# A change to a kernel

A Trainium2 kernel in raw Bass. Each change is traced through the code before it is run; then its result is given, and at the end why.

## The inputs

From the reference program:

~~~python
kernel_name = 'mk_seq_preln_d2_jaxref_r4_e1b466'
~~~

The reference program's inputs, by name, type and shape:

~~~text
L0_attn_x: float32 [1, 2048, 512]
L0_attn_W_xproj: float32 [96, 512]
L0_attn_W_dt: float32 [512, 64]
L0_attn_b_dt: float32 [512]
L0_attn_A_log: float32 [512, 16]
L0_attn_D_param: float32 [512]
L0_ffn_SU_ug: float32 [512]
L0_ffn_SU_dp: float32 [2048]
L0_ffn_Wscale_ug: float32 [4096]
L0_ffn_Wscale_dp: float32 [512]
L0_ffn_W_up: float32 [2048, 512]
L0_ffn_W_gate: float32 [2048, 512]
L0_ffn_W_down: float32 [512, 2048]
L1_attn_W_in: float32 [2048, 512]
L1_attn_conv_w: float32 [1024, 1024]
L1_attn_W_x: float32 [160, 1024]
L1_attn_W_dt: float32 [1024, 128]
L1_attn_b_dt: float32 [1024]
L1_attn_D: float32 [1024]
L1_attn_W_out: float32 [512, 1024]
L1_ffn_gate_w: float32 [64, 512]
L1_ffn_wg: float32 [64, 512, 192]
L1_ffn_wu: float32 [64, 512, 192]
L1_ffn_wd: float32 [64, 192, 512]
~~~

## The kernel

This version passes the check below. Parts that the changes do not touch are left out, as marked.

~~~python
import numpy as np
T, D = 2048, 512
P = 128
CH = 512
NCH = T // CH
TT = CH // P
KT = D // P
NS = 16
R = 64
F0 = 2048
M0 = F0 // P
HALF = M0 // 2
I1 = 1024
M1 = I1 // P
E, TOPK, CAP, FE = 64, 8, 128, 192
# ... lines 16 to 23 left out
HALVES = [(kind, c, part) for c in range(NCH) for kind, part in (("ffn", 0), ("ffn", 1), ("mixer", 0))]
# ... lines 25 to 32 left out
def build(nc, a):
# ... lines 34 to 40 left out
    sem = lambda n: top.enter_context(nc.semaphore(n))
    def wait(eng, s, v):
        if not (isinstance(v, int) and v <= 0):
            eng.wait_ge(s, v)
    def sb(ctx, name, shape, dt=fp32):
        return ctx.enter_context(nc.sbuf_tensor(name, shape, dt))
# ... lines 47 to 49 left out
    class Norm:
        def __init__(self, n, ctx):
# ... lines 52 to 57 left out
            self.xT = sem(n + "_xT")
            self.lo = sem(n + "_lo")
            self.st6 = sb(ctx, n + "_st6", [P, TT, 6])
# ... lines 61 to 66 stand in the diff
        ident = sb(small, "ident", [P, P])
        neghalf = sb(small, "neghalf", [P, TT])
        eps = sb(small, "eps", [P, TT])
        bank = [top.enter_context(nc.psum_tensor(f"bank{i}", [P, 512], fp32)) for i in range(8)]
        def norm_rstd(pool, n, c):
            pool.wait_ge(S_const, 1)
            pool.wait_ge(n.mv, c + 1)
# ... lines 74 to 82 stand in the diff
            xall = sb(A, "xall", [P, NCH, TT, D])
            wxp = sb(A, "wxp", [P, KT, P])
            wdt = sb(A, "wdt", [R, D])
# ... lines 86 to 93 left out
            cs = sb(A, "cs", [P, M2])
            state = sb(A, "state", [P, KT, NS])
            xnt = sb(A, "xnt", [P, 2, D])
# ... lines 97 to 102 stand in the diff
                raw_u = sb(prep_only, "raw_u", [P, 2, 4, 512])
                raw_d = sb(prep_only, "raw_d", [P, 2, M0 * P])
                wsdp = sb(prep_only, "wsdp", [P, D])
# ... lines 106 to 108 left out
            xn2T = sb(A, "xn2T", [P, 2, KT, CH], f32r)
# ... lines 110 to 116 left out
            xT = sb(A, "xT", [P, 2, KT, CH], f32r)
            y = [sb(A, f"y{i}", [P, KT, CH]) for i in range(2)]
            dl = [sb(A, f"dl{i}", [P, KT, CH]) for i in range(2)]
            u = sb(A, "u", [P, KT, CH])
            bx = sb(A, "bx", [P, KT, CH])
            hc = sb(A, "hc", [P, KT, CH])
            with ExitStack() as softplus_only:
                spr = sb(softplus_only, "spr", [P, KT, CH])
                spc = sb(softplus_only, "spc", [P, 2, CH])
            gate = sb(A, "gate", [P, KT, E])
            before_f = sb(A, "before_f", [P, P])
            before = sb(A, "before", [P, P], bf16)
            ones = sb(A, "ones", [P, P], bf16)
            chosen_sum = sb(A, "chosen_sum", [P, E], bf16)
            first_slot = sb(A, "first_slot", [P, E])
# ... lines 132 to 139 left out
            PB, PC, dA, PF = bank[0], bank[1], bank[2:4], bank[4:8]
            HB = bank[0:4]
# ... lines 142 to 144 left out
            S_bf = sem("butterfly"); S_sel = sem("selectors")
            S_su = [sem(f"up_stored{i}") for i in range(4)]; S_sd = [sem(f"down_stored{i}") for i in range(2)]
            S_wx = sem("winx_in"); S_cv = sem("conv_in"); S_pr = [sem("plain_in0"), sem("plain_in1")]
            S_fm = sem("fold_mm"); S_mh = sem("mixer_hi"); S_fl = sem("fold_lo"); S_wl = sem("plain_lo")
            S_ms = [sem("mixer_stored0"), sem("mixer_stored1")]
            S_ring = [sem(f"ring_in{i}") for i in range(RING)]; S_dk = sem("down_block_used")
# ... lines 151 to 157 stand in the diff
            S_g = sem("gate_mm"); S_up = sem("up_mm"); S_th = sem("tanh_done"); S_hg = sem("half_gated")
            S_gt = sem("gated"); S_ah = sem("gated_hi"); S_al = sem("gated_lo")
            S_dm = sem("down_mm"); S_de = sem("down_added"); S_x3 = sem("x3_stored")
# ... lines 161 to 164 left out
            HEAD = 5
            SPAN = 4 * NS
            state_at = lambda c, n, m: HEAD + SPAN * c + 4 * n + m
            DRAIN = HEAD + SPAN * NCH
# ... lines 169 to 182 left out
                spread(quanta[first:first + 2 * PER], range(state_at(c, 5, 0), state_at(c, 14, 1)))
# ... lines 184 to 211 stand in the diff
            LAST = route_at[-1] + 10
            def returned(what, c, i):
                if what == "yT":
                    return S_x1, TT * c + i + 1
                if what == "ffn_T":
                    return n2.lo, TT * c + i + 1
                if what == "mixer_T":
                    return n3.lo, TT * c + i + 1
                if what == "scan_T":
                    return n1.xT, TT * c + i + 1
                if what == "xdbl":
                    return S_h2, c + 1
                return S_rel, KT * c + i + 1
# ... lines 225 to 233 left out
            def tile_of(h, j):
                kind, _, part = HALVES[h]
# ... lines 236 to 239 left out
            def before_half(h):
                kind, c, part = HALVES[h]
# ... lines 242 to 244 left out
            with nc.Block() as block:
                @block.sync
                def _(sp):
# ... lines 248 to 254 left out
                    def load_raw(kind, g):
                        if kind == "d":
                            src = a["wdT"].rearrange("(m p) h -> p m h", p=P)[:, :, P * g:P * g + P]
                            sp.dma_start(rawd.rearrange("p (m h) -> p m h", m=M0), src).then_inc(S_rawd, 16)
                        else:
                            src = a["wgT" if g < 4 else "wuT"].rearrange("(k p) i -> p k i", p=P)[:, :, 512 * (g % 4):512 * (g % 4) + 512]
                            sp.dma_start(raw_u[:, g % 2], src).then_inc(S_raw[g % 2], 16)
                    def store_prep(i, m):
                        g = group_of[i]
                        sp.wait_ge(S_pl, 4 * i + m + 1)
                        if kinds[i] == "u":
                            for part in range(2):
                                dst = gate_up[g // 4, 4 * (g % 4):4 * (g % 4) + 4, :, m, part, :].rearrange("t p c -> p t c")
# ... lines 268 to 359 left out
                    for pos in range(LAST):
# ... lines 361 to 374 left out
                                fill_slots(4 * n, 4)
                        if pos == state_at(3, 0, 0):
                            for c in range(NCH):
                                zero_rows(c)
                        if pos == state_at(3, 8, 0):
                            sp.wait_ge(S_u, NCH)
                            for dst, src in ((gate[:, :, :], a["gateT"].rearrange("(k p) e -> p k e", p=P)), (before_f[:, :], a["before"]),
                                             (first_slot[:, :], a["first_slot"]), (number[:, :], a["number"])):
                                sp.dma_start(dst, src).then_inc(S_sm, 16)
                    sp.wait_ge(S_x3, 16 * NCH)
                    sp.wait_ge(S_fill, 16 * (2 + E // 4 + NCH))
                @block.tensor
                def _(pe):
                    def transposes(n, i, t, b, src):
                        pe.wait_ge(n.xn, i + 1)
                        for k in range(KT):
                            last = nc.tensor.transpose(b[:, k * P:(k + 1) * P], src[:, k * P:(k + 1) * P], ident[:, :])
                        last.then_inc(n.tp, 1)
# ... lines 393 to 396 left out
                    def quantum(h, kind, j):
                        kind_of_half, c, part = HALVES[h]
# ... lines 399 to 460 left out
                    def side(pos):
                        if pos in prep_at:
                            prep(*prep_at[pos])
                        if pos in fold_at:
                            fold(*fold_at[pos])
# ... lines 466 to 479 stand in the diff
                    def y_transposes(c, t, b):
                        pe.wait_ge(S_ya, NS * (c + 1))
                        for k in range(KT):
                            last = nc.tensor.transpose(b[:, k * P:(k + 1) * P], y[c % 2][:, k, t * P:(t + 1) * P], ident[:, :])
                        last.then_inc(S_yT, 1)
                    def xdbl(c, b):
                        pe.wait_ge(n1.xT, TT * c + TT)
                        for k in range(KT):
                            last = nc.tensor.matmul(b[:, :], wxp[:, k, :], y[c % 2][:, k, :], start=(k == 0), stop=(k == KT - 1))
                        last.then_inc(S_xd, 1)
# ... lines 490 to 515 stand in the diff
                        side(1)
                        xdbl(0, HB[0])
                        side(2)
                        for k in range(KT):
                            dt(0, k, HB[(k + 1) % 4])
                        side(3)
                        side(4)
                        pe.wait_ge(S_rel, TT)
# ... lines 524 to 546 stand in the diff
                        else:
                            pe.wait_ge(n4.xT, i)
                        transposes(n4, i, i % TT, HB[0], row[:, i % 2, 0:D])
# ... lines 550 to 590 left out
                def _(act):
# ... lines 592 to 616 left out
                    def side(pos):
# ... lines 618 to 631 left out
                    def evac(n, i, t, b, dst):
                        act.wait_ge(n.tp, i + 1)
                        nc.scalar.activation(dst[:, :, t * P:(t + 1) * P], b[:, :].rearrange("p (k q) -> p k q", k=KT),
                                             ACT.Copy).then_inc(n.xT, 1)
                    def split_x(c, b):
                        act.wait_ge(S_xd, c + 1)
                        nc.scalar.activation(dtr, b[0:R, :], ACT.Copy)
                        nc.scalar.activation(xdr[c % 2][:, :], b[:, :], ACT.Copy).then_inc(S_hi, 1)
                    def softplus_exp(c, k, b):
                        act.wait_ge(S_dt, KT * c + k + 1)
                        nc.scalar.activation(dl[c % 2][:, k, :], b[:, :], ACT.Abs, bias=b_dt[:, k:k + 1]).then_inc(S_abs, 1)
# ... lines 643 to 648 stand in the diff
                        nc.scalar.activation(dl[c % 2][:, :, :], dl[c % 2][:, :, :], ACT.Ln, bias=1.0).then_inc(S_ln, 1)
                    def y_init(c):
                        act.wait_ge(S_u, c + 1)
                        for k in range(KT):
                            last = nc.scalar.activation(y[c % 2][:, k, :], y[c % 2][:, k, :], ACT.Copy, scale=dpar[:, k:k + 1])
                        last.then_inc(S_yi, 1)
                    def decay(c, n, k):
                        i = KT * (NS * c + n) + k
# ... lines 657 to 679 stand in the diff
                        for k in range(KT):
                            softplus_exp(0, k, HB[(k + 1) % 4])
# ... lines 682 to 684 left out
                        y_init(0)
                        decay(0, 0, 0)
                        decay(0, 0, 1)
# ... lines 688 to 702 stand in the diff
                                decay(c, n + 1, 0)
                                decay(c, n + 1, 1)
                            elif c + 1 < NCH:
                                decay(c + 1, 0, 0)
# ... lines 707 to 712 stand in the diff
                    def route_T(i):
                        act.wait_ge(n4.tp, i + 1)
                        wait(act, S_lg, i)
                        nc.scalar.activation(x4T[:, :, :], HB[0][:, :].rearrange("p (k q) -> p k q", k=KT), ACT.Copy).then_inc(n4.xT, 1)
                    act.wait_ge(S_w, 16 * 10)
                    nc.scalar.activation(an[:, :, :], an[:, :, :], ACT.Exp).then_inc(S_an, 1)
# ... lines 719 to 729 stand in the diff
                        for c, t in mixer_T_in_drain:
                            if mixer_T_in_drain[c, t] == pos:
                                evac(n3, TT * c + t, t, HB[t], operand(half_of["mixer", c, 0])[:, 0])
# ... lines 733 to 739 left out
                def _(dve):
                    def stats(n, t, src):
                        nc.vector.bn_stats(n.st6[:, t, :], src[:, t, :]).then_inc(n.bn, 1)
                    def aggregate(n, c):
                        dve.wait_ge(S_const, 1)
                        dve.wait_ge(n.bn, TT * (c + 1))
# ... lines 746 to 756 stand in the diff
                        nc.vector.tensor_tensor(dst[:, 1, :, tok], b[:, :].rearrange("p (k q) -> p k q", k=KT),
                                                dst[:, 0, :, tok].bitcast(fp32), ALU.subtract).then_inc(n.lo, 1)
# ... lines 759 to 795 left out
                    def side(pos):
                        if pos - 1 in prep_at:
                            prep_lo(*prep_at[pos - 1])
                        if pos - 1 in fold_at:
                            fold_lo(*fold_at[pos - 1])
                        for h, kind, j in quanta_at.get(pos - 1, ()):
                            if kind == "up":
                                gated(h, j)
                            elif (kind, j) == ("down", HALF - 1):
                                down_added(h)
# ... lines 806 to 815 stand in the diff
                        nc.vector.tensor_tensor(u[:, :, :], dl[c % 2][:, :, :], y[c % 2][:, :, :], ALU.mult).then_inc(S_u, 1)
                    def x1_added(c, t, b):
                        dve.wait_ge(S_yT, TT * c + t + 1)
# ... lines 819 to 836 stand in the diff
                            stats(n3, t, xall[:, m])
                        aggregate(n3, m)
                    def scan_stats(c):
                        dve.wait_ge(S_x[c], 16)
                        for t in range(TT):
# ... lines 842 to 879 stand in the diff
                    def states(c):
                        for n in range(NS):
                            i = NS * c + n
                            dve.wait_ge(S_bb, i + 1)
                            wait(dve, S_sv, i)
                            wait(dve, S_cm, i)
# ... lines 886 to 892 stand in the diff
                            def scan(k):
                                dve.wait_ge(S_dA, KT * i + k + 1)
                                wait(dve, S_sv, NS * (c - 1) + n + 1)
                                nc.vector.tensor_tensor_scan(bx[:, k, :], dA[k % 2][:, :], bx[:, k, :], state[:, k, n:n + 1],
# ... lines 897 to 903 stand in the diff
                            scan(3)
                            side(state_at(c, n, 2))
                            norms(c, n, 2)
# ... lines 907 to 916 left out
                    def route(i, part):
# ... lines 918 to 920 left out
                        def after(s):
                            dve.wait_ge(S_const, 1)
                            dve.wait_ge(S_r, RS * i + s)
# ... lines 924 to 930 stand in the diff
                            nc.vector.reduce_max(rc[:, 0:1], HB[2][:, 0:E], AX.X).then_inc(S_r, 1)
                            after(1)
                            nc.vector.tensor_scalar(rc[:, 1:2], rc[:, 0:1], -1.0, None, ALU.mult).then_inc(S_r, 1)
# ... lines 934 to 950 left out
                        else:
# ... lines 952 to 964 left out
                            nc.vector.tensor_scalar(top8[:, 2, :], top8[:, 1, :], 0.0, FAR, ALU.is_equal, ALU.mult).then_inc(S_r, 1)
                            after(16)
                            nc.vector.scalar_tensor_tensor(out=idx[:, i % 2, :], in0=top8[:, 1, :], scalar=-1.0, in1=top8[:, 2, :],
# ... lines 968 to 973 stand in the diff
                    dve.wait_ge(S_an, 1)
                    nc.vector.tensor_scalar(an[:, :, :], an[:, :, :], -1.0, None, ALU.mult).then_inc(S_an, 1)
                    nc.vector.tensor_scalar(gsh[:, 0:M0], wsg, 0.5 / D ** 0.5, None, ALU.mult).then_inc(S_cs, 1)
# ... lines 977 to 980 left out
                    nc.vector.tensor_scalar(cs[:, 0:M0], cs[:, 0:M0], 0.5 / (D * F0 ** 0.5), None, ALU.mult).then_inc(S_cs, 1)
                    nc.vector.tensor_scalar(cs[:, M0:M2], cs[:, M0:M2], 0.5, None, ALU.mult).then_inc(S_cs, 1)
                    dve.wait_ge(S_st0, 1)
                    first_head()
                    for c in range(NCH):
                        states(c)
                    dve.wait_ge(S_sm, 16 * 4)
                    nc.vector.memset(ones[:, :], 1.0)
                    nc.vector.memset(chosen_sum[:, :], 0.0)
                    nc.vector.tensor_copy(before[:, :], before_f[:, :]).then_inc(S_bt, 1)
                    for pos in range(DRAIN, LAST):
                        side(pos)
# ... lines 993 to 1001 stand in the diff
                        if pos == DRAIN + 4:
# ... lines 1003 to 1012 stand in the diff
# ... lines 1013 to 1027 left out
                def _(pool):
                    def add(c, n):
# ... lines 1030 to 1041 left out
                    def side(pos):
                        for h, kind, j in quanta_at.get(pos - 2, ()):
                            if kind == "up":
                                gated_lo(h, j)
                    def butterfly(g, part):
# ... lines 1047 to 1067 left out
                    def correction(c, k):
                        pool.wait_ge(S_rs, KT * c + k + 1)
                        pool.wait_ge(S_rel, KT * c + k + 1)
                        nc.gpsimd.tensor_tensor(spc[:, k % 2, :], dl[c % 2][:, k, :], spc[:, k % 2, :], ALU.subtract).then_inc(S_co, 1)
                        pool.wait_ge(S_co, KT * c + k + 1)
                        nc.gpsimd.tensor_tensor(spr[:, k, :], spr[:, k, :], spc[:, k % 2, :], ALU.add).then_inc(S_sp, 1)
                    def softplus_sum(c):
                        pool.wait_ge(S_ln, c + 1)
                        pool.wait_ge(S_sp, KT * (c + 1))
                        nc.gpsimd.tensor_tensor(dl[c % 2][:, :, :], dl[c % 2][:, :, :], spr[:, :, :], ALU.add).then_inc(S_dl, 1)
                    def states(c):
                        for n in range(NS):
                            for m in range(4):
# ... lines 1081 to 1083 left out
                                if c >= 1 and (n, m) == (2, 2):
                                    norm_rstd(pool, n2, c - 1)
# ... lines 1086 to 1101 stand in the diff
                        nc.gpsimd.indirect_dma_start(a["slots"][:, :], bass.IndirectOffsetOnAxis(idx[:, i % 2, k:k + 1], 0),
                                                     row[:, i % 2, :], None, bounds_check=E * P - 1, oob_is_err=False).then_inc(S_sct[i % 2], 16)
                    norm_rstd(pool, n1, 0)
# ... lines 1105 to 1113 stand in the diff
                        side(pos)
                        if pos == DRAIN + 5:
# ... lines 1116 to 1337 left out
~~~

## The check

Each version is built for the chip and then run in the instruction-level simulator with its race detector on. The run must end, and the outputs must be finite and agree with the reference within bounds. A version can fail by a data race, a semaphore race, a deadlock, NaN or inf, wrong values, a read of memory that it has not written, or a refusal by the build. The simulator fills memory that was never written with NaN and refuses most reads of bytes that still belong to an earlier tile.

## Change 1, to the kernel above

~~~diff
--- before.py
+++ after.py
@@ -61,6 +61,10 @@
             self.mvt = sb(ctx, n + "_mvt", [P, TT, 2])
             self.vet = sb(ctx, n + "_vet", [P, TT])
             self.rst = sb(ctx, n + "_rst", [P, TT])
+            self.ngt = sb(ctx, n + "_ngt", [P, TT])
+            self.nbt = sb(ctx, n + "_nbt", [P, TT])
+            self.ng = sem(n + "_ng")
+            self.nb = sem(n + "_nb")
     with top:
         S_const = sem("constants_ready")
         small = top.enter_context(ExitStack())
@@ -74,9 +78,9 @@
             nc.gpsimd.tensor_tensor(n.vet[:, :], n.mvt[:, :, 1], eps[:, :], ALU.add).then_inc(n.ve, 1)
             pool.wait_ge(n.ve, c + 1)
             nc.gpsimd.tensor_tensor(n.rst[:, :], n.vet[:, :], neghalf[:, :], ALU.pow).then_inc(n.rs, 1)
-        def normalize(n, t, dst, src):
-            return nc.vector.tensor_scalar(dst, src[:, t, :], n.mvt[:, t, 0:1], n.rst[:, t:t + 1],
-                                           ALU.subtract, ALU.mult).then_inc(n.xn, 1)
+            pool.wait_ge(n.rs, c + 1)
+            pool.wait_ge(n.ng, c + 1)
+            nc.gpsimd.tensor_tensor(n.nbt[:, :], n.ngt[:, :], n.rst[:, :], ALU.mult).then_inc(n.nb, 1)
         A = ExitStack()
         with A:
             n1, n2, n3, n4 = (Norm(n, A) for n in ("n1", "n2", "n3", "n4"))
@@ -97,6 +101,8 @@
             dtr = xnt[0:R, 0, :]
             xdr = [sb(A, f"xdr{i}", [P, CH], f32r) for i in range(2)]
             th = sb(A, "th", [P, 2, CH])
+            one = sb(A, "one", [P, 1])
+            minus_one = sb(A, "minus_one", [P, 1])
             with ExitStack() as prep_only:
                 staged_u = sb(prep_only, "staged_u", [P, 2, 4, 512], f32r)
                 staged_d = sb(prep_only, "staged_d", [P, 2, 2, 512], f32r)
@@ -151,7 +157,7 @@
             S_an = sem("decay_rates"); S_cs = sem("scales_ready"); S_st0 = sem("state_zeroed")
             S_xd = sem("xdbl_mm"); S_hi = sem("xdbl_hi"); S_h2 = sem("xdbl_split"); S_dt = sem("dt_mm")
             S_abs = sem("sp_abs"); S_exp = sem("sp_exp"); S_ln = sem("sp_ln"); S_rel = sem("sp_relu")
-            S_sp = sem("sp_corrected"); S_rs = sem("sp_rounded"); S_co = sem("sp_rest"); S_dl = sem("delta_ready"); S_u = sem("u_ready"); S_yi = sem("y_init")
+            S_sp = sem("sp_corrected"); S_ro = sem("sp_one_added"); S_rs = sem("sp_rounded"); S_co = sem("sp_rest"); S_dl = sem("delta_ready"); S_u = sem("u_ready"); S_yi = sem("y_init")
             S_bb = sem("b_bcast"); S_cb = sem("c_bcast"); S_dA = sem("dA_ready"); S_bm = sem("bx_made")
             S_sc = sem("scanned"); S_sv = sem("state_saved"); S_cm = sem("h_weighted"); S_ya = sem("y_added")
             S_yT = sem("y_transposed"); S_x1 = sem("x1_made")
@@ -184,28 +190,29 @@
             spread(quanta[-4 * PER:-PER], range(DRAIN + 2, DRAIN + 2 + 3 * PER))
             spread(quanta[-PER:], range(DRAIN + 6 + 3 * PER, DRAIN + 6 + 4 * PER))
             END = DRAIN + 6 + 4 * PER
-            kinds = ["u", "u", "d"] * 4
+            kinds = [w for w in "duuuduuuduud"]
             group_of = [kinds[:i].count(kinds[i]) for i in range(len(kinds))]
             prep_places = list(range(1, HEAD)) + [state_at(0, n, m) for n in range(11) for m in range(4)]
             prep_at = {place: (i // 4, i % 4) for i, place in enumerate(prep_places)}
             fold_at = {state_at(0, 12 + m, 1): (0, m) for m in range(KT)} | {state_at(1, 1 + m, 1): (1, m) for m in range(KT)}
             FOLDS, PLAINS = 2 * KT, 2 * M1
             plain_at = {state_at(1, 5, 1) + 3 * i // 2: i for i in range(PLAINS)}
-            borrow_at = {}
+            borrowed_b, borrowed_c = {}, {}
             for c in range(NCH):
                 for t in range(TT):
+                    bank_of = borrowed_b if t % 2 else borrowed_c
                     if c >= 1:
-                        borrow_at[state_at(c, 1 + t // 2, t % 2)] = ("yT", c - 1, t)
-                        borrow_at[state_at(c, 3 + t // 2, t % 2)] = ("ffn_T", c - 1, t)
+                        bank_of[c, 1 + t // 2] = ("yT", c - 1, t)
+                        bank_of[c, 3 + t // 2] = ("ffn_T", c - 1, t)
                         if t < 2:
-                            borrow_at[state_at(c, 15, t)] = ("mixer_T", c - 1, t)
+                            bank_of[c, 15] = ("mixer_T", c - 1, t)
                     if c >= 2 and t >= 2:
-                        borrow_at[state_at(c, 0, t - 2)] = ("mixer_T", c - 2, t)
+                        bank_of[c, 0] = ("mixer_T", c - 2, t)
                     if c + 1 < NCH:
-                        borrow_at[state_at(c, 5 + t // 2, t % 2)] = ("scan_T", c + 1, t)
-                        borrow_at[state_at(c, 9 + t, 0)] = ("dt", c + 1, t)
+                        bank_of[c, 5 + t // 2] = ("scan_T", c + 1, t)
+                        bank_of[c, 9 + t // 2] = ("dt", c + 1, t)
                 if c + 1 < NCH:
-                    borrow_at[state_at(c, 7, 0)] = ("xdbl", c + 1, 0)
+                    borrowed_c[c, 7] = ("xdbl", c + 1, 0)
             mixer_T_in_drain = {(2, 2): DRAIN, (2, 3): DRAIN + 1, (3, 0): DRAIN + 4 + 3 * PER, (3, 1): DRAIN + 4 + 3 * PER,
                                 (3, 2): DRAIN + 5 + 3 * PER, (3, 3): DRAIN + 5 + 3 * PER}
             route_at = [DRAIN + 12 + 5 * i for i in range(12)] + [END + 1 + 3 * i for i in range(4)]
@@ -466,14 +473,16 @@
                         for q in quanta_at.get(pos, ()):
                             quantum(*q)
                     def bcast_b(c, n):
+                        if n and (c, n - 1) in borrowed_b:
+                            pe.wait_ge(*returned(*borrowed_b[c, n - 1]))
+                        if n == 0 and (c - 1, NS - 1) in borrowed_b:
+                            pe.wait_ge(*returned(*borrowed_b[c - 1, NS - 1]))
                         wait(pe, S_bm, NS * c + n)
                         nc.tensor.matmul(PB[:, :], sel[:, n:n + 1].to_broadcast([P, P]), xdr[c % 2][:, :],
                                          start=True, stop=True).then_inc(S_bb, 1)
                     def bcast_c(c, n):
-                        for m in (1, 0):
-                            if state_at(c, n, m) in borrow_at:
-                                pe.wait_ge(*returned(*borrow_at[state_at(c, n, m)]))
-                                break
+                        if (c, n) in borrowed_c:
+                            pe.wait_ge(*returned(*borrowed_c[c, n]))
                         wait(pe, S_cm, NS * c + n)
                         nc.tensor.matmul(PC[:, :], sel[:, NS + n:NS + n + 1].to_broadcast([P, P]), xdr[c % 2][:, :],
                                          start=True, stop=True).then_inc(S_cb, 1)
@@ -490,26 +499,27 @@
                     def dt(c, k, b):
                         pe.wait_ge(S_h2, c + 1)
                         nc.tensor.matmul(b[:, :], wdt[:, k * P:(k + 1) * P], dtr, start=True, stop=True).then_inc(S_dt, 1)
-                    def borrowed(c, n, m):
-                        if state_at(c, n, m) not in borrow_at:
-                            return
-                        what, b, i = borrow_at[state_at(c, n, m)]
-                        if m and state_at(c, n, 0) in borrow_at:
-                            pe.wait_ge(*returned(*borrow_at[state_at(c, n, 0)]))
-                        else:
-                            wait(pe, S_cm, NS * c + n)
-                        if what == "yT":
-                            y_transposes(b, i, PC)
-                        elif what == "ffn_T":
-                            transposes(n2, TT * b + i, i, PC, xnt[:, i % 2, :])
-                        elif what == "mixer_T":
-                            transposes(n3, TT * b + i, i, PC, xnt[:, i % 2, :])
-                        elif what == "scan_T":
-                            transposes(n1, TT * b + i, i, PC, xnt[:, i % 2, :])
-                        elif what == "xdbl":
-                            xdbl(b, PC)
-                        else:
-                            dt(b, i, PC)
+                    def borrowed(c, n):
+                        for b, lent in ((PC, borrowed_c), (PB, borrowed_b)):
+                            if (c, n) not in lent:
+                                continue
+                            what, of, i = lent[c, n]
+                            if b is PC:
+                                wait(pe, S_cm, NS * c + n)
+                            else:
+                                pe.wait_ge(S_bm, NS * c + n + 1)
+                            if what == "yT":
+                                y_transposes(of, i, b)
+                            elif what == "ffn_T":
+                                transposes(n2, TT * of + i, i, b, xnt[:, i % 2, :])
+                            elif what == "mixer_T":
+                                transposes(n3, TT * of + i, i, b, spr[:, i, :])
+                            elif what == "scan_T":
+                                transposes(n1, TT * of + i, i, b, xnt[:, i % 2, :])
+                            elif what == "xdbl":
+                                xdbl(of, b)
+                            else:
+                                dt(of, i, b)
                     def first_head():
                         for t in range(TT):
                             transposes(n1, t, t, HB[t], xnt[:, t % 2, :])
@@ -524,23 +534,25 @@
                         bcast_b(0, 0)
                     def states(c):
                         for n in range(NS):
-                            borrowed(c, n, 0)
                             side(state_at(c, n, 0))
-                            borrowed(c, n, 1)
+                            borrowed(c, n)
+                            if (c, n) not in borrowed_c:
+                                bcast_c(c, n)
                             side(state_at(c, n, 1))
-                            bcast_c(c, n)
+                            side(state_at(c, n, 2))
+                            if (c, n) in borrowed_c:
+                                bcast_c(c, n)
                             if n + 1 < NS:
                                 bcast_b(c, n + 1)
                             elif c + 1 < NCH:
                                 bcast_b(c + 1, 0)
-                            side(state_at(c, n, 2))
                             side(state_at(c, n, 3))
                     def mixer_T(c, t):
                         if c == 2:
                             pe.wait_ge(S_cm, NS * NCH)
                         else:
                             pe.wait_ge(S_r, RS * 3 * TT)
-                        transposes(n3, TT * c + t, t, HB[t], xnt[:, t % 2, :])
+                        transposes(n3, TT * c + t, t, HB[t], spr[:, t, :])
                     def route_T(i):
                         if i == 0:
                             pe.wait_ge(n2.lo, TT * NCH)
@@ -643,6 +655,12 @@
                         nc.scalar.activation(spr[:, k, :], b[:, :], ACT.Relu, bias=b_dt[:, k:k + 1]).then_inc(S_rel, 1)
                         act.wait_ge(S_abs, KT * c + k + 1)
                         nc.scalar.activation(dl[c % 2][:, k, :], dl[c % 2][:, k, :], ACT.Exp, scale=-1.0).then_inc(S_exp, 1)
+                    def rounded_sum(c, k):
+                        act.wait_ge(S_exp, KT * c + k + 1)
+                        wait(act, S_sp, KT * c + k - 1)
+                        nc.scalar.activation(spc[:, k % 2, :], dl[c % 2][:, k, :], ACT.Identity, bias=one[:, 0:1]).then_inc(S_ro, 1)
+                        act.wait_ge(S_ro, KT * (c - 1) + k + 1)
+                        nc.scalar.activation(spc[:, k % 2, :], spc[:, k % 2, :], ACT.Identity, bias=minus_one[:, 0:1]).then_inc(S_rs, 1)
                     def softplus_ln(c):
                         act.wait_ge(S_exp, KT * (c + 1))
                         act.wait_ge(S_sp, KT * (c + 1))
@@ -657,23 +675,46 @@
                         act.wait_ge(S_dl, c + 1)
                         wait(act, S_sc, i - 1)
                         nc.scalar.activation(dA[k % 2][:, :], dl[c % 2][:, k, :], ACT.Exp, scale=an[:, k, n:n + 1]).then_inc(S_dA, 1)
-                    def borrowed(pos):
-                        if pos not in borrow_at:
-                            return
-                        what, c, i = borrow_at[pos]
-                        if what == "ffn_T":
-                            evac(n2, TT * c + i, i, PC, xn2T[:, 0])
-                        elif what == "mixer_T":
-                            evac(n3, TT * c + i, i, PC, xT[:, 0])
-                        elif what == "scan_T":
-                            evac(n1, TT * c + i, i, PC, y[c % 2])
-                        elif what == "xdbl":
-                            split_x(c, PC)
-                        elif what == "dt":
-                            softplus_exp(c, i, PC)
+                    def borrowed(c, n):
+                        for b, lent in ((PC, borrowed_c), (PB, borrowed_b)):
+                            if (c, n) not in lent:
+                                continue
+                            what, of, i = lent[c, n]
+                            if what == "ffn_T":
+                                evac(n2, TT * of + i, i, b, xn2T[:, 0])
+                            elif what == "mixer_T":
+                                evac(n3, TT * of + i, i, b, xT[:, 0])
+                            elif what == "scan_T":
+                                evac(n1, TT * of + i, i, b, y[of % 2])
+                            elif what == "xdbl":
+                                split_x(of, b)
+                            elif what == "dt":
+                                softplus_exp(of, i, b)
+                    def normed(n, c, t, dst):
+                        act.wait_ge(n.nb, c + 1)
+                        nc.scalar.activation(dst, xall[:, c, t, :], ACT.Identity, bias=n.nbt[:, t:t + 1],
+                                             scale=n.rst[:, t:t + 1]).then_inc(n.xn, 1)
+                    def norms(c, n, m):
+                        if c >= 1:
+                            if (n, m) in ((2, 3), (3, 2)):
+                                for t in ((0, 1) if n == 2 else (2, 3)):
+                                    wait(act, n2.tp, TT * (c - 1) + t - 1 if n == 3 else 0)
+                                    normed(n2, c - 1, t, xnt[:, t % 2, :])
+                            if (n, m) == (14, 3):
+                                for t in range(TT):
+                                    normed(n3, c - 1, t, spr[:, t, :])
+                        if c + 1 < NCH and (n, m) in ((4, 3), (5, 2)):
+                            for t in ((0, 1) if n == 4 else (2, 3)):
+                                wait(act, n2.tp, TT * c)
+                                wait(act, n1.tp, TT * (c + 1) + t - 1 if n == 5 else 0)
+                                normed(n1, c + 1, t, xnt[:, t % 2, :])
                     def first_head():
                         for t in range(TT):
-                            evac(n1, t, t, HB[t], y[0])
+                            wait(act, n1.tp, t - 1)
+                            normed(n1, 0, t, xnt[:, t % 2, :])
+                            if t >= 1:
+                                evac(n1, t - 1, t - 1, HB[t - 1], y[0])
+                        evac(n1, TT - 1, TT - 1, HB[TT - 1], y[0])
                         side(1)
                         split_x(0, HB[0])
                         side(2)
@@ -688,15 +729,20 @@
                     def states(c):
                         for n in range(NS):
                             i = NS * c + n
-                            borrowed(state_at(c, n, 0))
                             side(state_at(c, n, 0))
                             decay(c, n, 2)
                             decay(c, n, 3)
-                            borrowed(state_at(c, n, 1))
+                            norms(c, n, 0)
+                            borrowed(c, n)
                             side(state_at(c, n, 1))
-                            if n == 13 and c + 1 < NCH:
+                            norms(c, n, 1)
+                            if n in (9, 10) and c + 1 < NCH:
+                                rounded_sum(c + 1, 2 * n - 18)
+                                rounded_sum(c + 1, 2 * n - 17)
+                            if n == 12 and c + 1 < NCH:
                                 softplus_ln(c + 1)
                             side(state_at(c, n, 2))
+                            norms(c, n, 2)
                             act.wait_ge(S_sc, KT * (i + 1))
                             nc.scalar.activation(state[:, :, n:n + 1], bx[:, :, CH - 1:CH], ACT.Copy).then_inc(S_sv, 1)
                             if n + 1 < NS:
@@ -707,6 +753,7 @@
                                 decay(c + 1, 0, 1)
                                 y_init(c + 1)
                             side(state_at(c, n, 3))
+                            norms(c, n, 3)
                     def route_exp(i):
                         act.wait_ge(S_r, RS * i + 2)
                         nc.scalar.activation(rt[:, 0, :], HB[2][:, 0:E], ACT.Exp, bias=rc[:, 1:2], accum_out=rc[:, 2:3]).then_inc(S_ex, 1)
@@ -719,11 +766,19 @@
                     nc.scalar.activation(sel[:, :], self32[:, :], ACT.Copy).then_inc(S_sel, 1)
                     act.wait_ge(S_an, 2)
                     act.wait_ge(S_cs, 5)
+                    act.wait_ge(S_const, 1)
                     first_head()
                     for c in range(NCH):
                         states(c)
                     for pos in range(DRAIN, LAST):
                         side(pos)
+                        if pos in (DRAIN + 6, DRAIN + 8):
+                            for t in range(pos - DRAIN - 6, pos - DRAIN - 4):
+                                wait(act, n2.tp, TT * (NCH - 1) + t - 1 if t >= 2 else 0)
+                                normed(n2, NCH - 1, t, xnt[:, t % 2, :])
+                        if pos == mixer_T_in_drain[3, 0] - 1:
+                            for t in range(TT):
+                                normed(n3, NCH - 1, t, spr[:, t, :])
                         if pos in (DRAIN + 7, DRAIN + 9):
                             for t in range(pos - DRAIN - 7, pos - DRAIN - 5):
                                 evac(n2, TT * (NCH - 1) + t, t, HB[t], xn2T[:, 0])
@@ -746,11 +801,8 @@
                         for t in range(TT):
                             last = nc.vector.bn_aggr(n.mvt[:, t, :], n.st6[:, t, :])
                         last.then_inc(n.mv, 1)
-                    def normed(n, c, t, src):
-                        dve.wait_ge(n.rs, c + 1)
-                        if t >= 2:
-                            dve.wait_ge(n.tp, TT * c + t - 1)
-                        normalize(n, t, xnt[:, t % 2, :], src)
+                        dve.wait_ge(n.mv, c + 1)
+                        nc.vector.tensor_scalar(n.ngt[:, :], n.mvt[:, :, 0], -1.0, None, ALU.mult).then_inc(n.ng, 1)
                     def split_lo(n, i, t, b, dst):
                         dve.wait_ge(n.xT, i + 1)
                         tok = slice(t * P, (t + 1) * P)
@@ -806,10 +858,19 @@
                     def split_x_lo(c, b):
                         dve.wait_ge(S_hi, c + 1)
                         nc.vector.tensor_tensor(xdr[c % 2][96:P, :], b[96:P, :], xdr[c % 2][96:P, :].bitcast(fp32), ALU.subtract).then_inc(S_h2, 1)
-                    def rounded_sum(c, k):
-                        dve.wait_ge(S_exp, KT * c + k + 1)
-                        wait(dve, S_sp, KT * c + k - 1)
-                        nc.vector.tensor_scalar(spc[:, k % 2, :], dl[c % 2][:, k, :], 1.0, 1.0, ALU.add, ALU.subtract).then_inc(S_rs, 1)
+                    def first_softplus():
+                        for k in range(KT):
+                            dve.wait_ge(S_exp, k + 1)
+                            dve.wait_ge(S_rel, k + 1)
+                            wait(dve, S_sp, k - 1)
+                            nc.vector.tensor_scalar(spc[:, k % 2, :], dl[0][:, k, :], 1.0, 1.0, ALU.add, ALU.subtract).then_inc(S_rs, 1)
+                            dve.wait_ge(S_rs, k + 1)
+                            nc.vector.tensor_tensor(spc[:, k % 2, :], dl[0][:, k, :], spc[:, k % 2, :], ALU.subtract).then_inc(S_co, 1)
+                            dve.wait_ge(S_co, k + 1)
+                            nc.vector.tensor_tensor(spr[:, k, :], spr[:, k, :], spc[:, k % 2, :], ALU.add).then_inc(S_sp, 1)
+                        dve.wait_ge(S_ln, 1)
+                        dve.wait_ge(S_sp, KT)
+                        nc.vector.tensor_tensor(dl[0][:, :, :], dl[0][:, :, :], spr[:, :, :], ALU.add).then_inc(S_dl, 1)
                     def delta_x(c):
                         dve.wait_ge(S_dl, c + 1)
                         dve.wait_ge(n1.xT, TT * (c + 1))
@@ -819,18 +880,19 @@
                         nc.vector.tensor_tensor(xall[:, c, t, :], xall[:, c, t, :], b[:, :], ALU.add).then_inc(S_x1, 1)
                         dve.wait_ge(S_x1, TT * c + t + 1)
                         stats(n2, t, xall[:, c])
-                    def borrowed(pos):
-                        if pos not in borrow_at:
-                            return
-                        what, c, i = borrow_at[pos]
-                        if what == "yT":
-                            x1_added(c, i, PC)
-                        elif what == "ffn_T":
-                            split_lo(n2, TT * c + i, i, PC, xn2T)
-                        elif what == "mixer_T":
-                            split_lo(n3, TT * c + i, i, PC, xT)
-                        elif what == "xdbl":
-                            split_x_lo(c, PC)
+                    def borrowed(c, n):
+                        for b, lent in ((PC, borrowed_c), (PB, borrowed_b)):
+                            if (c, n) not in lent:
+                                continue
+                            what, of, i = lent[c, n]
+                            if what == "yT":
+                                x1_added(of, i, b)
+                            elif what == "ffn_T":
+                                split_lo(n2, TT * of + i, i, b, xn2T)
+                            elif what == "mixer_T":
+                                split_lo(n3, TT * of + i, i, b, xT)
+                            elif what == "xdbl":
+                                split_x_lo(of, b)
                     def mixer_stats(m):
                         dve.wait_ge(S_de, TT * (half_of["ffn", m, 1] + 1))
                         for t in range(TT):
@@ -842,38 +904,18 @@
                             stats(n1, t, xall[:, c])
                         aggregate(n1, c)
                     def norms(c, n, m):
-                        if c >= 1:
-                            if (n, m) == (2, 1):
-                                aggregate(n2, c - 1)
-                            if (n, m) in ((2, 3), (3, 2)):
-                                for t in ((0, 1) if n == 2 else (2, 3)):
-                                    wait(dve, n3.tp, TT * (c - 1))
-                                    normed(n2, c - 1, t, xall[:, c - 1])
-                            if (n, m) == (14, 1):
-                                mixer_stats(c - 1)
-                            if n + 1 == NS and m >= 2 or (n, m) == (14, 3):
-                                for t in ((0, 1) if n == 14 else (m,)):
-                                    dve.wait_ge(S_dt, KT * min(c + 2, NCH))
-                                    dve.wait_ge(n2.tp, TT * c)
-                                    normed(n3, c - 1, t, xall[:, c - 1])
-                        if c + 1 < NCH:
-                            if (n, m) == (3, 3):
-                                scan_stats(c + 1)
-                            if (n, m) in ((4, 3), (5, 2)):
-                                for t in ((0, 1) if n == 4 else (2, 3)):
-                                    wait(dve, n2.tp, TT * c)
-                                    normed(n1, c + 1, t, xall[:, c + 1])
-                            if 9 <= n < 9 + KT and m == 2:
-                                rounded_sum(c + 1, n - 9)
+                        if c >= 1 and (n, m) == (2, 1):
+                            aggregate(n2, c - 1)
+                        if c >= 1 and (n, m) == (14, 1):
+                            mixer_stats(c - 1)
+                        if c + 1 < NCH and (n, m) == (3, 3):
+                            scan_stats(c + 1)
                     def first_head():
                         scan_stats(0)
-                        for t in range(TT):
-                            normed(n1, 0, t, xall[:, 0])
                         side(1)
                         split_x_lo(0, HB[0])
                         side(2)
-                        for k in range(KT):
-                            rounded_sum(0, k)
+                        first_softplus()
                         side(3)
                         side(4)
                         delta_x(0)
@@ -886,7 +928,6 @@
                             dve.wait_ge(S_u, c + 1)
                             nc.vector.tensor_tensor(bx[:, :, :], u[:, :, :], PB[:, :].unsqueeze(1).to_broadcast([P, KT, CH]),
                                                     ALU.mult).then_inc(S_bm, 1)
-                            borrowed(state_at(c, n, 0))
                             side(state_at(c, n, 0))
                             norms(c, n, 0)
                             dve.wait_ge(S_bm, i + 1)
@@ -897,7 +938,7 @@
                                                              ALU.mult, ALU.add).then_inc(S_sc, 1)
                             scan(0)
                             scan(1)
-                            borrowed(state_at(c, n, 1))
+                            borrowed(c, n)
                             side(state_at(c, n, 1))
                             norms(c, n, 1)
                             scan(2)
@@ -924,7 +965,8 @@
                         if part == 0:
                             wait(dve, S_sct[i % 2], 16 * TOPK * (i // 2))
                             dve.wait_ge(n4.rs, i + 1)
-                            normalize(n4, t, r[:, 0:D], xall[:, c])
+                            nc.vector.tensor_scalar(r[:, 0:D], xall[:, c, t, :], n4.mvt[:, t, 0:1], n4.rst[:, t:t + 1],
+                                                    ALU.subtract, ALU.mult).then_inc(n4.xn, 1)
                         elif part == 1:
                             nc.vector.tensor_copy(r[:, ROW - 1:ROW], number[:, :])
                             dve.wait_ge(S_lg, i + 1)
@@ -968,6 +1010,8 @@
                                                            op0=ALU.add, op1=ALU.add).then_inc(S_r, 1)
                     nc.vector.memset(state[:, :, :], 0.0).then_inc(S_st0, 1)
                     nc.vector.memset(eps[:, :], EPS)
+                    nc.vector.memset(one[:, :], 1.0)
+                    nc.vector.memset(minus_one[:, :], -1.0)
                     nc.vector.memset(gsh[:, M0:M2], 0.5)
                     nc.vector.memset(neghalf[:, :], -0.5).then_inc(S_const, 1)
                     dve.wait_ge(S_w, 16 * 10)
@@ -993,9 +1037,6 @@
                         for c, t in mixer_T_in_drain:
                             if c == 3 and mixer_T_in_drain[c, t] == pos + 2 and t == 0:
                                 mixer_stats(c)
-                            if c == 3 and mixer_T_in_drain[c, t] == pos + 1:
-                                dve.wait_ge(n2.tp, TT * NCH)
-                                normed(n3, c, t, xall[:, c])
                             if mixer_T_in_drain[c, t] == pos:
                                 split_lo(n3, TT * c + t, t, HB[t], operand(half_of["mixer", c, 0]))
                         c = NCH - 1
@@ -1003,10 +1044,6 @@
                             for t in range(TT):
                                 x1_added(c, t, HB[t])
                             aggregate(n2, c)
-                        if pos in (DRAIN + 6, DRAIN + 8):
-                            for t in range(pos - DRAIN - 6, pos - DRAIN - 4):
-                                dve.wait_ge(n3.tp, TT * c)
-                                normed(n2, c, t, xall[:, c])
                         if pos in (DRAIN + 7, DRAIN + 9):
                             for t in range(pos - DRAIN - 7, pos - DRAIN - 5):
                                 split_lo(n2, TT * c + t, t, HB[t], xn2T)
@@ -1086,16 +1123,19 @@
                                 if c >= 1 and (n, m) == (14, 2):
                                     norm_rstd(pool, n3, c - 1)
                                 if c + 1 < NCH:
-                                    if (n, m) == (4, 2):
+                                    if (n, m) == (4, 1):
                                         norm_rstd(pool, n1, c + 1)
-                                    if 9 <= n < 9 + KT and m == 3:
-                                        correction(c + 1, n - 9)
-                                    if (n, m) == (13, 3):
+                                    if n in (9, 10) and m == 3:
+                                        correction(c + 1, 2 * n - 18)
+                                        correction(c + 1, 2 * n - 17)
+                                    if (n, m) == (13, 1):
                                         softplus_sum(c + 1)
+                                if c == 0 and (n, m) in butterflies:
+                                    for part in butterflies[n, m]:
+                                        butterfly(1 + n // 4, part)
                             add(c, n)
-                            if c == 0:
-                                for part in {2: (0,), 0: (1, 2), 1: ()}[n % 3] if 2 <= n < 10 else ():
-                                    butterfly((n + 1) // 3, part)
+                    butterflies = {(0, 1): (0,), (1, 1): (1,), (2, 1): (2,), (4, 1): (0,), (5, 1): (1,), (6, 1): (2,),
+                                   (8, 1): (0, 1), (9, 1): (2,)}
                     def rows_out(i, k):
                         if k == 0:
                             pool.wait_ge(S_r, RS * (i + 1))
@@ -1105,9 +1145,6 @@
                     pool.wait_ge(S_w, 16 * 10)
                     for part in range(3):
                         butterfly(0, part)
-                    for k in range(KT):
-                        correction(0, k)
-                    softplus_sum(0)
                     for c in range(NCH):
                         states(c)
                     for pos in range(DRAIN, LAST):
~~~

### Trace

**Step 1. The hunks.**
- Norm: adds `ngt`, `nbt`, and semaphores `ng`, `nb`.
- `norm_rstd`: adds a Pool product `ngt * rst` into `nbt`; `normalize` is gone.
- New [P,1] constants `one` and `minus_one`.
- New semaphore `S_ro`.
- Prep order becomes "duuuduuuduud"; `borrow_at` becomes `borrowed_b` (PB) and `borrowed_c` (PC).
- PE: `bcast_b` and `bcast_c` waits; `borrowed(c, n)`; n3 transposes read `spr[:, t, :]` instead of `xnt`; `states` is reordered.
- ACT: `rounded_sum`, `normed`, `norms`, and drain norms, with n3 written to `spr`.
- DVE: `ng` is made in `aggregate`; `first_softplus` is added; norms and loans are trimmed; n4 is inlined.
- Pool: `norm_rstd`, `correction` and `softplus_sum` are moved, and so are the butterflies.

**Step 2. New constants.** `one` and `minus_one` are memset before `memset(neghalf).then_inc(S_const, 1)` on the same queue. ACT adds `act.wait_ge(S_const, 1)` before `first_head`. Both are legal [P,1] fp32 biases. Closed by that wait.

**Step 3. Bias algebra.** `ngt = -mean`, `nbt = -mean * rstd`, and ACT computes `x * rst + nbt`, which is the same normalization. DVE waits `n.mv, c + 1` before reading `mvt`. Pool waits `n.rs` and `n.ng`, then raises `nb`. ACT waits `nb`. For n1 to n3 every read has its producer. For n4, the lines that make its `mv` and call its rstd are left out, so whether `ng` is raised for it is not decided here.

**Step 4. Softplus for chunk 0.** `first_softplus` raises `S_rs`, `S_co` and `S_sp` to 4 each and `S_dl` to 1, with waits between dependent DVE operations. ACT `softplus_ln` waits `S_sp >= 4`. DVE then waits `S_ln >= 1`. There is no cycle, because the four `S_sp` steps come before the `S_ln` wait.

**Step 5. Softplus for later chunks.** For c = 1, k = 0: wait `S_exp >= 5` and `S_sp >= 3`, write `spc` slot 0, raise `S_ro` to 1, wait `S_ro >= 4*0+0+1 = 1`, subtract one, and raise `S_rs` to 5. For k = 2 the wait is `S_sp >= 5`, so correction 0 has released slot 0. For c = 3, k = 3, `S_ro` must be 12, which is three chunks of four. The loop gives calls k = 0,1 at n = 9 and 2,3 at n = 10, and the dt loans sit at `9 + t // 2`. The counts agree.

**Step 6. PB loans.** At (1,1), `yT` t = 1 uses PB after `S_bm >= 18`, so the bx product has read PB. `bcast_b(1, 2)` waits `S_x1 >= 2`, which is the DVE read of PB. At (1,15), `mixer_T` t = 1 is followed by `bcast_b(2, 0)` waiting on `returned(*borrowed_b[1, 15])`, so `n3.lo >= 2`. At (0,9), dt t = 1 returns at `S_rel >= 6`. The PC side keeps the `S_cm` wait, and `bcast_c` waits for the return. Can DVE and PE block each other? DVE takes its loan after `scan(1)`. For the bank itself PE needs only `S_bm` of the same n for PB and earlier `S_cm` for PC. No cycle appears in the printed part.

**Step 7. `xnt` reuse.** `dtr` is `xnt[0:R, 0, :]`. `normed(n2, c-1, 0)` at (c,2,3) overwrites it. ACT has already waited `S_dt` in `softplus_exp` for chunk c, so the dt matmuls have read it. For n1, the waits are `n2.tp >= TT*c` and, for t = 2, `n1.tp >= TT*(c+1)+1`. Both hold.

**Step 8. `spr` against softplus.** n3 rows go to `spr` at (c,14,3). `softplus_sum(c + 1)` reads `spr` at (c,13,1) on Pool, and the n3 rstd sequence follows on the same queue at (14,2). ACT waits its `nb`. Core k reaches that last instruction only after its share of the earlier one, so the reads are over. Transposes of t = 2,3 are at (c+1,0), and Relu writes return at (c+1,9) behind `S_dt`, which is on PE after those transposes. Within softplus the reuse is ordered.

**Step 9. Who else owns the bytes of `spr`?** The allocation reads:
`with ExitStack() as softplus_only:` / `spr = sb(softplus_only, ...)` / `spc = ...`, then, after that stack has closed, `gate = sb(A, "gate", [P, KT, E])`, `before_f`, `before`, `ones`, `chosen_sum`, `first_slot`.
A context-managed tensor is deallocated on exit, so these later tensors take its space. `spr` is 4*512*4 = 8192 bytes per partition. `gate` is 1024 bytes, `before_f` 512, `before` 256, `ones` 256, `chosen_sum` 128 and `first_slot` 256. From the start of `spr`, `spr[:, 0, :]` (2048 bytes) covers `gate`, `before_f`, `before` and `ones`, and `spr[:, 1, :]` begins over `chosen_sum`. The guard for this overlay is on SP: at `state_at(3, 8, 0)`, `sp.wait_ge(S_u, NCH)`, then DMAs into `gate`, `before_f`, `first_slot` and `number`. `S_u = 4` means that chunk 3's delta has been used, so `softplus_sum(3)`, the last use of `spr` before the change, is over.

**Step 10. New use of `spr` after the guard.** Chunk 3 now runs, at (14,3), `normed(n3, c - 1, t, spr[:, t, :])` for t = 0..3. The drain runs it again for chunk 3 at `mixer_T_in_drain[3, 0] - 1`. Is the first ordered with the gate DMA? ACT waits `n3.nb >= 3`, which comes from Pool and DVE statistics. The DMA raises `S_sm`, and the printed wait on it is `dve.wait_ge(S_sm, 16 * 4)` after all of `states`. DVE issues that after the n3 statistics at (3,14,1), so it gives ACT no order. SP's later issues do not prove completion: the Trainium skill's DMA page says that only the full semaphore count shows that data has landed. So no wait on `S_sm` orders the ACT write with the DMA write to the same bytes.

**Step 11. The other consequences.** If the DMA lands first, ACT replaces `gate` and `before_f` with normalized rows, and DVE copies those into `before`. Routing would then be wrong. The drain writes cover `ones`, `before` and `chosen_sum` again after DVE has filled them. PE's n3 reads at (3,15) also lack a wait on `S_sm`. These follow the first conflict.

**Step 12. Remaining places.** `butterflies` is assigned after `def states` but before its first call, so the lookup works. The space growth is some hundred bytes. The `mixer_T_in_drain` reads of `spr[2]` and `spr[3]` are evacuated on ACT before the drain rewrite.

**Step 13. Weighing.** The clash on the reused `spr` bytes exists on every schedule, in chunk 3, before any router value is computed. Wrong values and a possible n4 stall would come later. The forecast is a data race between the DMAs into `gate` and `before_f` and ACT's n3 writes into `spr`.

Verdict before the run: it fails with a data race (chance of passing: 5 in 100).

### Result

The version read memory that it had not written, or went out of bounds.

~~~text
RuntimeError: Attempt to read data for sbuf tensor before_f (id: 73) accessed memory that's potentially conflicting with
  - spr (line 46, 
~~~

## Trying a fix

Steps 9 to 11 found it: in the cut message, `before_f` (id 73) is read while `spr` owns its bytes. Rows of chunks 2 and 3 belong in `xnt`; the loads must also await chunk 1's transposes, `n3.tp >= 8`. `n4` needs no `nbt`; waiting for `ng` would likely stall it.

~~~diff
--- before.py
+++ after.py
@@ -80,4 +80,6 @@
             nc.gpsimd.tensor_tensor(n.rst[:, :], n.vet[:, :], neghalf[:, :], ALU.pow).then_inc(n.rs, 1)
             pool.wait_ge(n.rs, c + 1)
+            if n is n4:
+                return
             pool.wait_ge(n.ng, c + 1)
             nc.gpsimd.tensor_tensor(n.nbt[:, :], n.ngt[:, :], n.rst[:, :], ALU.mult).then_inc(n.nb, 1)
@@ -146,4 +148,5 @@
             PB, PC, dA, PF = bank[0], bank[1], bank[2:4], bank[4:8]
             HB = bank[0:4]
+            n3_row = lambda c, t: spr[:, t, :] if c + 2 < NCH else xnt[:, t % 2, :]
             S_x = [sem(f"x_in{c}") for c in range(NCH)]; S_w = sem("weights_in")
             S_raw = [sem("raw_in0"), sem("raw_in1")]; S_rawd = sem("raw_down_in")
@@ -386,4 +389,5 @@
                         if pos == state_at(3, 8, 0):
                             sp.wait_ge(S_u, NCH)
+                            sp.wait_ge(n3.tp, TT * (NCH - 2))
                             for dst, src in ((gate[:, :, :], a["gateT"].rearrange("(k p) e -> p k e", p=P)), (before_f[:, :], a["before"]),
                                              (first_slot[:, :], a["first_slot"]), (number[:, :], a["number"])):
@@ -514,5 +518,5 @@
                                 transposes(n2, TT * of + i, i, b, xnt[:, i % 2, :])
                             elif what == "mixer_T":
-                                transposes(n3, TT * of + i, i, b, spr[:, i, :])
+                                transposes(n3, TT * of + i, i, b, n3_row(of, i))
                             elif what == "scan_T":
                                 transposes(n1, TT * of + i, i, b, xnt[:, i % 2, :])
@@ -553,5 +557,5 @@
                         else:
                             pe.wait_ge(S_r, RS * 3 * TT)
-                        transposes(n3, TT * c + t, t, HB[t], spr[:, t, :])
+                        transposes(n3, TT * c + t, t, HB[t], n3_row(c, t))
                     def route_T(i):
                         if i == 0:
@@ -702,6 +706,11 @@
                                     normed(n2, c - 1, t, xnt[:, t % 2, :])
                             if (n, m) == (14, 3):
-                                for t in range(TT):
-                                    normed(n3, c - 1, t, spr[:, t, :])
+                                for t in range(TT if c + 1 < NCH else 2):
+                                    act.wait_ge(n2.tp, TT * c)
+                                    normed(n3, c - 1, t, n3_row(c - 1, t))
+                            if c + 1 == NCH and (n, m) == (15, 2):
+                                for t in (2, 3):
+                                    act.wait_ge(n3.tp, TT * (c - 1) + t - 1)
+                                    normed(n3, c - 1, t, n3_row(c - 1, t))
                         if c + 1 < NCH and (n, m) in ((4, 3), (5, 2)):
                             for t in ((0, 1) if n == 4 else (2, 3)):
@@ -777,7 +786,9 @@
                                 wait(act, n2.tp, TT * (NCH - 1) + t - 1 if t >= 2 else 0)
                                 normed(n2, NCH - 1, t, xnt[:, t % 2, :])
-                        if pos == mixer_T_in_drain[3, 0] - 1:
-                            for t in range(TT):
-                                normed(n3, NCH - 1, t, spr[:, t, :])
+                        for t in range(TT):
+                            if pos == mixer_T_in_drain[3, t] - 1:
+                                act.wait_ge(n2.tp, TT * NCH)
+                                act.wait_ge(n3.tp, TT * (NCH - 1) + (t - 1 if t >= 2 else 0))
+                                normed(n3, NCH - 1, t, n3_row(NCH - 1, t))
                         if pos in (DRAIN + 7, DRAIN + 9):
                             for t in range(pos - DRAIN - 7, pos - DRAIN - 5):
~~~

After the guard, nothing printed writes or reads `spr`, and no space is added. In `xnt`, slots 0 and 1 are refilled only after `n3.tp` reaches 9 and 10, and 13 and 14 in the drain; `evac` takes the same counts. The new `sp` wait could stall only if `pe` needed a load issued after it to reach state 0 of chunk 3. Faults in left-out routing or fold lines remain the main risk. Chance of passing: 66 in 100.

The patched version passed the check.

The run confirms the patch as a whole (not run on a chip); no hunk was tested alone. It cures the fault. Chunks 2 and 3 give up the four `spr` rows and return to two `xnt` slots, with waits between pairs. The `n4` stall was a guess at left-out lines: the early return is unproven.

## Why change 1 failed

The deciding rule comes from the check: the simulator refuses most reads of bytes that still belong to an earlier tile. Before the change these bytes were protected because the last use of `spr` came before `S_u` reached `NCH`, the count that SP awaits ahead of the loads. The reader is likely `tensor_copy(before[:, :], before_f[:, :])` after `states`, the only printed read of `before_f`.

A chip would be harmed too (not run): with the load landed first, the code itself puts normalized rows over `gate` and `before_f`.

The trace in hindsight. Steps 9 to 11 reached the cause, but step 13 ranked it wrongly. Step 11 described the reported event: "ACT replaces `gate` and `before_f` with normalized rows, and DVE copies those into `before`". It called the result wrong values, though the check "refuses most reads of bytes that still belong to an earlier tile".

Step 13 took the two writes to the same bytes, which it placed "on every schedule", for the first report. The message reports no race. Both writes had executed before the refused read, so the detector had let the pair pass.

The trace looked for new uses from chunk 3's (14,3) on. Chunk 1's rows are written at (2,14,3) and its last two are transposed at (3,0), and no printed wait makes `S_u`, the guard of the loads, cover those transposes. The patched version adds the `n3.tp` wait for them. It also removes step 11's second fault, the drain writes over `ones`, `before` and `chosen_sum`, by sending those rows to `xnt`.

Step 13's possible n4 stall had no supporting line, and the run of the patched version does not settle it.

To carry over. When a change gives a scratch tensor a later use, check which tensors are allocated after its stack closes and whether the guard on their first write, by load or by engine, covers that use, its last read included. If the old name is written after the new one, with the two writes ordered, and the new name is then read, expect a stale-tile refusal rather than assuming a race comes first.
